# A change to a kernel

A Trainium2 kernel in raw Bass. Each change is traced through the code before it is run; then its result is given, and at the end why.

## The inputs

The reference program's inputs, by name, type and shape:

~~~text
x: float32 [1024, 512]
src: int32 [32768]
dst: int32 [32768]
L0_gnn_weight: float32 [512, 512]
L0_gnn_bias: float32 [512]
L0_ffn_Wg: float32 [512, 8]
L0_ffn_bg: float32 [8]
L0_ffn_W1: float32 [8, 512, 256]
L0_ffn_b1: float32 [8, 256]
L0_ffn_W2: float32 [8, 256, 512]
L0_ffn_b2: float32 [8, 512]
L0_ffn_Ws1: float32 [512, 256]
L0_ffn_bs1: float32 [256]
L0_ffn_Ws2: float32 [256, 512]
L0_ffn_bs2: float32 [512]
L1_gnn_weight: float32 [8, 512, 512]
L1_gnn_bias: float32 [512]
L1_ffn_weight: float32 [512, 512]
~~~

## The kernel

This version passes the check below. Parts that the changes do not touch are left out, as marked.

~~~python
from contextlib import ExitStack
import concourse.bass as bass
from concourse import mybir
F32 = mybir.dt.float32
F32R = mybir.dt.float32r
BF16 = mybir.dt.bfloat16
I32 = mybir.dt.int32
U32 = mybir.dt.uint32
ALU = mybir.AluOpType
ACT = mybir.ActivationFunctionType
AX_X = mybir.AxisListType.X
ABSMAX = bass.bass_isa.ReduceOp.absmax
MAX = bass.bass_isa.ReduceOp.max
P = 128
N = 1024
D = 512
NB = N // P
# ... lines 18 to 22 left out
NW = N // WD
SH = P // WD
SL = N // SH
# ... lines 26 to 28 left out
DPT = N // TILES
# ... lines 30 to 33 left out
NE = 9
F = 256
FB = F // P
# ... lines 37 to 39 left out
EXACT = 4096
HALVES = N // 512
XQ_FROM = (0, 1, 3, 5, 7, 8)
XQ_PARTS = len(XQ_FROM) - 1
ADDED_BY_DMA = 4
CK = 64 + NE
# ... lines 46 to 56 stand in the diff
          wc_in, bias1_in, wf_in, out):
    ctx = ExitStack()
    with ctx:
        base = (nc.sbuf_base + 31) // 32 * 32
        def at(name, shape, dt, offset):
            return nc.alloc_sbuf_tensor_at(name, shape, dt, offset=base + int(offset * KB))
        def sem(name):
            return ctx.enter_context(nc.semaphore(name))
        AT = at("AT", [P, NB, N], F32R, 0)
        xT_hi = at("xT_hi", [P, KD, N], F32R, 32)
        xT_lo = at("xT_lo", [P, KD, N], F32R, 48)
# ... lines 68 to 70 left out
        ident = at("ident", [P, P], F32, 204)
        identb = at("identb", [P, P], BF16, 204.5)
# ... lines 73 to 78 left out
        comb = at("comb", [P, NB, NE], F32, 205.5625)
        degs = at("degs", [P, 8, NB], F32, 205.875)
        b1T = at("b1T", [P, NE * FB], F32, 206.125)
        few = at("few", [P, 32], F32, 206.25)
        (mult_max, mult_max_all, w_amax, w_amax_all, w_scale, w_unscale, x_amax, x_amax_all) = \
# ... lines 84 to 90 left out
        bigflag = at("bigflag", [1, 1], I32, 206.375)
# ... lines 92 to 97 left out
        A = at("A", [P, NB, N], F32, U + 0)
        S = at("S", [P, NB, N], F32R, U + 64)
        B = at("B", [P, NB, N], BF16, U + 32)
        y = at("y", [P, NB, D], F32, U + 48)
        y_hi = at("y_hi", [P, NB, D], F32R, U + 0)
        y_lo = at("y_lo", [P, NB, D], F32R, U + 16)
# ... lines 104 to 118 left out
        tilemm_i = at("tilemm_i", [P, 2, 2], I32, 31.5)
        tilemm = at("tilemm", [P, 2, 2], F32, 31.5625)
        tileno = at("tileno", [P, 2, 2], F32, 31.625)
        off = at("off", [P, 4], F32, 31.6875)
# ... lines 123 to 129 stand in the diff
        sF = at("sF", [P, TILES], F32, U + 76)
        jT = at("jT", [P, TILES], F32, U + 77)
        oh_row = at("oh_row", [P, RING, 2, P], BF16, U + 64)
# ... lines 133 to 151 left out
        h_hi = [at(f"h_hi{i}", [P, FB, N], F32R, U + 48 + 16 * i) for i in range(2)]
        h_lo = [at(f"h_lo{i}", [P, FB, N], F32R, U + 56 + 16 * i) for i in range(2)]
        hrelu = at("hrelu", [P, 2, 512], F32, U + 80)
        combT = at("combT", [P, N], F32R, U + 84)
# ... lines 156 to 163 left out
        comb2 = at("comb2", [P, NB, NE], F32, U + 91.6875)
        gate_rows = at("gate_rows", [16, N], F32, U + 92)
# ... lines 166 to 176 left out
        xhT = at("xhT", [P, KD, N], F32, U + 32)
        xq = at("xq", [P, KD, N], BF16, U + 84)
# ... lines 179 to 183 left out
        bank = [ctx.enter_context(nc.psum_tensor(f"bank{i}", [P, 512], F32)) for i in range(8)]
# ... lines 185 to 189 left out
        bias0_ld = sem("bias0_ld")
# ... lines 191 to 208 left out
        oh_used = sem("oh_used")
        win_done = sem("win_done")
        win_kept = sem("win_kept")
# ... lines 212 to 220 stand in the diff
        dinv0_ready = sem("dinv0_ready")
        y_hi_ready = sem("y_hi_ready")
        y_lo_ready = sem("y_lo_ready")
# ... lines 224 to 256 left out
        moe_done = sem("moe_done")
        moe_added = sem("moe_added")
        spilled = sem("spilled")
        degmax_ready = sem("degmax_ready")
        big_all = sem("big_all")
        big_ready = sem("big_ready")
        deg1_done = sem("deg1_done")
        deg1_kept = sem("deg1_kept")
        deg1_pow = sem("deg1_pow")
        dinv1_ready = sem("dinv1_ready")
        b_zero = sem("b_zero")
# ... lines 268 to 270 left out
        xw_done = sem("xw_done")
        xw_taken = sem("xw_taken")
        prop_done = sem("prop_done")
        b_done = sem("b_done")
# ... lines 275 to 306 left out
        def _(sp):
            sp.dma_start(dst_i[:, :], dst_in).then_inc(edges_in, 16)
            sp.dma_start(src_i[:, :], src_in).then_inc(edges_in, 16)
            for m in range(NB):
                sp.dma_start(x[:, m, :], x_in[m * P:(m + 1) * P, :]).then_inc(x_ld[m], 16)
                if m == 1:
                    sp.dma_start(w0_raw[:, :, :], w0_in.rearrange("(k p) n -> p k n", p=P)).then_inc(w0_ld, 16)
            sp.dma_start(wg_raw[:, :, :], wg_in.rearrange("(k p) n -> p k n", p=P)).then_inc(small_ld, 16)
            sp.dma_start(bgb[:, :], bg_in.partition_broadcast(P)).then_inc(small_ld, 16)
            sp.dma_start(b1T[:, :], b1_in).then_inc(small_ld, 16)
            for n in range(2 * NB):
# ... lines 318 to 331 stand in the diff
            def refill(e, i):
                for k in range(2):
                    sp.wait_ge(whi_done[k], e + 1)
                    sp.wait_ge(wlo_done[k], e + 1)
                    load_expert(k, e + 2, i)
            refill(0, 0)
            sp.wait_ge(small_zero, 2)
            for r in range(3):
                sp.dma_start(b2_raw[32 * r:32 * r + NE, :], b2_in).then_inc(b2_ld, 16)
            with sp.Fori(0, 3) as t:
                refill(2 * t + 1, 1)
                refill(2 * t + 2, 0)
            sp.dma_start(wc_raw[:, :, :], wc_in[0].rearrange("(k p) n -> p k n", p=P)).then_inc(wc_ld, 16)
            def load_cheb(s):
                sp.wait_ge(wchi_done, s)
                sp.wait_ge(wclo_done, s)
                src = wc_in[s] if isinstance(s, int) else wc_in[bass.ds(s, 1), :, :].rearrange("e a b -> (e a) b")
                sp.dma_start(wc_raw[:, :, :], src.rearrange("(k p) n -> p k n", p=P)).then_inc(wc_ld, 16)
            load_cheb(1)
            for m in range(NB):
                sp.wait_ge(moe_added, (NE - 1) * NB + m + 1)
                sp.dma_start(x_spill[:, m, :], x[:, m, :]).then_inc(spilled, 16)
            with sp.Fori(2, KC) as s:
                load_cheb(s)
            sp.wait_ge(wchi_done, KC)
            sp.wait_ge(wclo_done, KC)
            sp.dma_start(wc_raw[:, :, :], wf_in.rearrange("(k p) n -> p k n", p=P)).then_inc(wc_ld, 16)
            sp.wait_ge(spilled, 16 * NB)
            sp.wait_ge(prop_done, (KC - 2) * NB)
            sp.dma_start(xr[:, :, :], x_spill).then_inc(x_back, 16)
            sp.dma_start(bias1[:, :], bias1_in.partition_broadcast(P)).then_inc(bias1_ld, 16)
            for m in range(ADDED_BY_DMA):
                sp.wait_ge(b_done, NB * (KC - 1) + m + 1)
                sp.dma_start(out[m * P:(m + 1) * P, :], b[1][:, m, :]).then_inc(residual_stored, 16)
            for m in range(ADDED_BY_DMA, NB):
                sp.wait_ge(out_ready, m - ADDED_BY_DMA + 1)
                sp.dma_start(out[m * P:(m + 1) * P, :], b[1][:, m, :]).then_inc(stored, 16)
            sp.wait_ge(residual_stored, 16 * ADDED_BY_DMA)
            sp.wait_ge(out_added, 16 * ADDED_BY_DMA)
            sp.wait_ge(stored, 16 * (NB - ADDED_BY_DMA))
        @block.gpsimd
        def _(pool):
            steps = [0]
            def link(ins):
                steps[0] += 1
                ins.then_inc(pool_step, 1)
                pool.wait_ge(pool_step, steps[0])
# ... lines 379 to 392 left out
            nc.gpsimd.memset(comb[:, :, NE - 1], 0.5).then_inc(consts, 1)
            nc.gpsimd.memset(onecol[:, :].bitcast(F32), 1.0).then_inc(consts, 1)
            pool.wait_ge(consts, 11)
            nc.gpsimd.tensor_copy(identb[:, :], ident[:, :]).then_inc(consts, 1)
            pool.wait_ge(path_ready, 1)
            other = pool.value_load(unsorted[0:1, 0:1], min_val=0, max_val=1)
            with pool.If(other > 0):
# ... lines 400 to 411 left out
            def ln_rows(i, m):
                pool.wait_ge(ln_var[i], m + 1)
                link(nc.gpsimd.tensor_scalar(veps[:, i, m:m + 1], meanvar[:, i, m, 1:2], EPS, None, ALU.add))
                link(nc.gpsimd.tensor_tensor(rstd[:, i, m:m + 1], veps[:, i, m:m + 1], nhalf[:, 0:1], ALU.pow))
                nc.gpsimd.tensor_scalar(shift[:, i, m:m + 1], meanvar[:, i, m, 0:1], rstd[:, i, m:m + 1], -1.0,
                                        ALU.mult, ALU.mult).then_inc(ln_rstd[i], 1)
            def split_lo(out_lo, raw, hi, done):
                nc.gpsimd.tensor_tensor(out_lo, raw, hi.bitcast(F32), ALU.subtract).then_inc(done, 1)
            def x_biased(m):
                pool.wait_ge(ln_norm[0], m + 1)
                nc.gpsimd.tensor_tensor(x[:, m, :], x[:, m, :], bias0[:, :], ALU.add).then_inc(xb_ready, 1)
            for m in range(NB):
# ... lines 424 to 437 stand in the diff
                split_lo(w_lo[i][k][:, :, :], w_raw[i][k][:, :, :], w_hi[i][k][:, :, :], wlo_done[k])
            for k in range(2):
                expert_lo(k, 0, 0)
            for m in range(NB):
                ln_rows(1, m)
            def hidden_lo(n, i, j):
                pool.wait_ge(hhi_done, n + 1)
                f, half = j % FB, j // FB
                cols = slice(half * 512, half * 512 + 512)
# ... lines 447 to 464 left out
            nc.gpsimd.tensor_tensor(comb_parts[:, :, 64:64 + NE], comb2[:, :, :], comb_parts[:, :, 0:NE].bitcast(F32),
                                    ALU.subtract).then_inc(comb_parts_ready, 1)
            pool.wait_ge(b2_hi_done, 1)
            pool.wait_ge(comb_parts_ready, 3)
            nc.gpsimd.tensor_tensor(b2_parts[32:32 + NE, :], b2_raw[32:32 + NE, :], b2_parts[32:32 + NE, :].bitcast(F32),
                                    ALU.subtract).then_inc(b2_ready, 1)
            pool.wait_ge(b2_ready, 1)
            with pool.Fori(0, 3) as t:
# ... lines 473 to 490 stand in the diff
            pool.wait_ge(x_back, 16)
            pool.wait_ge(bias1_ld, 16)
            def xr_biased(m):
                nc.gpsimd.tensor_tensor(xr[:, m, :], xr[:, m, :], bias1[:, :], ALU.add).then_inc(xr_ready, 1)
# ... lines 495 to 497 left out
            nc.gpsimd.partition_all_reduce(w_amax_all, w_amax, P, ABSMAX).then_inc(wamax_all, 1)
# ... lines 499 to 503 left out
            for m in range(ADDED_BY_DMA):
                pool.wait_ge(fp8_scaled, m + 1)
                nc.gpsimd.dma_start(out[m * P:(m + 1) * P, :], scaled_out[:, m, :], accum_op=ALU.add).then_inc(out_added, 16)
        @block.scalar
        def _(act):
# ... lines 509 to 524 left out
            def counted(g):
# ... lines 526 to 528 left out
                nc.scalar.activation(B[:, :, dsts], counts, ACT.Sign).then_inc(win_kept, 1)
                copy(A[:, :, dsts], counts, win_kept)
            def placed(k, banks):
                for q in range(2):
                    act.wait_ge(at_done, 2 * k + q + 1)
                    n = 2 * k + q
                    if n >= AT_RING:
                        act.wait_ge(at_placed[n % AT_RING], 16 * (n // AT_RING))
                    copy(at_stage[:, n % AT_RING, :], bank[banks[q]][:, :], at_kept)
# ... lines 538 to 547 stand in the diff
                    counted(2 * kt - 1)
                counted(2 * kt)
                if kt == NB - 1:
                    counted(NG - 1)
# ... lines 552 to 554 left out
                    copy(wg_hilo[:, :, 0:8], wg_raw[:, :, :], wg_hi_done)
                if kt == 1:
                    act.wait_ge(w0_split, 2)
# ... lines 558 to 573 stand in the diff
            for k in range(2):
                expert_hi(k, 0, 0, 0)
            for m in range(NB + 1):
                if m < NB:
# ... lines 578 to 580 left out
            def hidden(e, i, j):
                n = 4 * e + j
                act.wait_ge(h_done, n + 1)
                if not (isinstance(n, int) and n < 2):
# ... lines 585 to 591 left out
            def gate_copy(half):
                act.wait_ge(gate_done, half + 1)
                copy(gate_rows[:, half * 512:half * 512 + 512], bank[2 + half][0:16, :], gate_kept)
# ... lines 595 to 604 left out
            def moe_step(e, i, t, nxt=True, refill=True):
                if nxt:
# ... lines 607 to 609 left out
                    if isinstance(e, int) and e == 0:
                        act.wait_ge(comb_ready, 1)
                        act.wait_ge(small_zero, 2)
                        copy(comb_parts[:, :, 0:NE], comb[:, :, :], comb_parts_ready, scale=2.0)
                        copy(comb_parts[:, :, 32:32 + NE], comb[:, :, :], comb_parts_ready, scale=2.0)
                if refill:
                    act.wait_ge(h_done, 4 * (e + 1))
                    expert_hi(0, e + 2, i, t + 1)
                    act.wait_ge(moe_done, NB * (e + 1))
# ... lines 619 to 629 left out
            def cheb_hi(s, i):
                act.wait_ge(wc_ld, 16 * (s + 1))
                if not isinstance(s, int) or s >= 2:
                    act.wait_ge(xw_done, NB * (s - 1))
                copy(wc_hi[i][:, :, :], wc_raw[:, :, :], wchi_done)
            cheb_hi(0, 0)
            for m in range(NB + 1):
                if m < NB:
                    normalise(2, m, x[:, m, :])
                if m == NB - 1:
                    for half in range(HALVES):
                        act.wait_ge(deg_rows, half + 1)
# ... lines 642 to 649 stand in the diff
            act.wait_ge(dinv1_ready, 1)
            act.wait_ge(spilled, 16 * NB)
            for m in range(NB):
                scaled_hi(0, m, 0)
            with act.Fori(0, 3) as t:
                for j in range(2):
                    s = 2 * t + 1 + j
                    for m in range(NB):
                        scaled_hi(s, m, 1 - j)
                        if m == 0:
                            cheb_hi(s + 1, j)
# ... lines 661 to 665 left out
            for m in range(NB + 1):
                if m < NB:
                    act.wait_ge(b_done, NB * (KC - 1) + m + 1)
# ... lines 669 to 691 left out
        def _(dve):
# ... lines 693 to 695 left out
            def link(ins):
                chain[1] += 1
                ins.then_inc(dve_step[chain[0]], 1)
                dve.wait_ge(dve_step[chain[0]], chain[1])
# ... lines 700 to 702 left out
            def turn_lo(i, m):
                dve.wait_ge(ln_hi[i], m + 1)
                cols = slice(m * P, (m + 1) * P)
                nc.vector.tensor_tensor(xT_lo[:, :, cols], bank[turn_bank(i, m)][:, :].rearrange("p (k n) -> p k n", k=KD),
                                        xT_hi[:, :, cols].bitcast(F32), ALU.subtract).then_inc(ln_lo[i], 1)
# ... lines 708 to 713 left out
            nc.vector.scalar_tensor_tensor(joint[:, :], dst_i[:, :], float(SH), shi_i[:, :], ALU.mult, ALU.add).then_inc(idx_rows, 1)
# ... lines 715 to 726 left out
            nc.vector.tensor_tensor(rel[:, :].rearrange("p (t h) -> p t h", h=2), turned[:, 0, :, :],
                                    tbase[:, :].rearrange("p (t h) -> p t h", h=2), ALU.subtract).then_inc(idx_kept, 1)
# ... lines 729 to 731 left out
            nc.vector.tensor_scalar(unsorted[:, :], offall[:, :], 0.0, None, ALU.is_gt).then_inc(path_ready, 1)
# ... lines 733 to 745 left out
            def w0_low():
                dve.wait_ge(w0_split, 1)
                nc.vector.tensor_tensor(w0_lo[:, :, :], w0_raw[:, :, :], w0_hi[:, :, :].bitcast(F32), ALU.subtract).then_inc(w0_split, 1)
            group(0).then_inc(first_rows, 1)
            first_stats(0)
            def sorted_path():
                dve.wait_ge(first_rows, 1)
                nc.vector.engine_nop().then_inc(oh_ready, 1)
# ... lines 754 to 765 left out
            def general_path():
# ... lines 767 to 772 left out
                for c in range(2):
                    nc.vector.tensor_scalar(diag[:, c, :], ident[:, :], pairmm[:, c:c + 1], None, ALU.mult).then_inc(diag_ready, 1)
# ... lines 775 to 783 left out
                link(nc.vector.tensor_tensor(wcol[:, 3:4], wcol[:, 1:2], wcol[:, 2:3], ALU.subtract))
                nc.vector.tensor_scalar(wcol[:, 3:4], wcol[:, 3:4], 1.0, None, ALU.max).then_inc(wcol_ready, 1)
                dve.wait_ge(tab_rows, 1)
                link(nc.vector.tensor_copy(tabf[:, :], bank[3][0:1, 0:NW + 1]))
                nc.vector.tensor_copy(tab[:, 0:NW + 1], tabf[:, :]).then_inc(tab_ready, 1)
                nc.vector.tensor_tensor(tab[:, NW + 1:2 * NW + 1], bank[3][0:1, P:P + NW], tabf[:, 0:NW], ALU.subtract).then_inc(tab_ready, 1)
                dve.wait_ge(tab_ready, 2)
                for kt in range(NB):
                    for w in range(2 * WG * kt, 2 * WG * (kt + 1)):
# ... lines 793 to 795 left out
                        with dve.Fori(first, after) as v:
                            dve.wait_ge(oh_used, v + 1)
                            slot = v & (RING - 1)
                            for h in range(2):
                                tile = (v + shift) * 2 + h
                                nc.vector.tensor_scalar(oh_row[:, bass.ds(slot, 1), h, :], iotab[:, :].rearrange("p (a n) -> p a n", a=1),
                                                        wbase[:, w:w + 1], jT[:, bass.ds(tile, 1)], ALU.add, ALU.is_equal)
# ... lines 803 to 813 left out
            with dve.If(other < 1):
                new_chain()
                sorted_path()
            with dve.Else():
                new_chain()
# ... lines 819 to 836 stand in the diff
                    dve.wait_ge(xb_ready, m + 1)
                    nc.vector.scalar_tensor_tensor(x[:, m, :], bank[GCN_BANKS[m % 4]][:, :], degs[:, DINV0, m:m + 1], x[:, m, :],
                                                   ALU.mult, ALU.add).then_inc(gcn_kept, 1)
# ... lines 840 to 843 left out
            def hidden_hi(n, i, j):
                dve.wait_ge(relu_done, n + 1)
                f, half = j % FB, j // FB
                nc.vector.tensor_copy(h_hi[i][:, f, half * 512:half * 512 + 512], hrelu[:, j % 2, :]).then_inc(hhi_done, 1)
# ... lines 848 to 851 left out
            link(nc.vector.tensor_tensor(gate[:, :, :], logits[:, :, 0:8],
                                         bgb[:, :].rearrange("p (o n) -> p o n", o=1).broadcast_to([P, NB, 8]), ALU.add))
            last = nc.vector.tensor_tensor(gate[:, :, :], logits[:, :, 8:16], gate[:, :, :], ALU.add)
            link(last)
            for m in range(NB):
                last = nc.vector.max(top8[:, m, :], gate[:, m, :])
            link(last)
            for m in range(NB):
                last = nc.vector.max_index(top8i[:, m, :], top8[:, m, :], gate[:, m, :])
            nc.vector.tensor_tensor(pair[:, 0, :], top8[:, :, 1], top8[:, :, 0], ALU.subtract).then_inc(topdiff, 1)
            link(nc.vector.engine_nop())
# ... lines 863 to 865 left out
            link(nc.vector.tensor_scalar(pair[:, 2, :], pair[:, 1, :], 1.0, None, ALU.add))
            link(nc.vector.reciprocal(pair[:, 3, :], pair[:, 2, :]))
            link(nc.vector.tensor_tensor(pair[:, 4, :], pair[:, 1, :], pair[:, 3, :], ALU.mult))
            for m in range(NB):
                nc.vector.tensor_scalar(sel1[:, m, :], iota8[:, :], topi[:, m, 0:1], pair[:, 3, m:m + 1], ALU.is_equal, ALU.mult)
                last = nc.vector.tensor_scalar(sel2[:, m, :], iota8[:, :], topi[:, m, 1:2], pair[:, 4, m:m + 1], ALU.is_equal, ALU.mult)
            link(last)
            nc.vector.tensor_tensor(comb[:, :, 0:8], sel1[:, :, :], sel2[:, :, :], ALU.add).then_inc(comb_ready, 1)
            dve.wait_ge(comb_ready, 1)
            nc.vector.tensor_scalar(comb2[:, :, :], comb[:, :, :], 2.0, None, ALU.mult).then_inc(comb2_ready, 1)
            for j in range(4):
                hidden_hi(4 + j, 1, j)
            def expert_added(e, m):
                dve.wait_ge(moe_done, NB * e + m + 1)
                if isinstance(e, int):
# ... lines 881 to 887 stand in the diff
                if max_of_AT:
                    for n in range(AT_RING):
                        dve.wait_ge(at_placed[n], 16 * 2 * NB // AT_RING)
# ... lines 891 to 903 stand in the diff
                expert_added(0, m)
            with dve.Fori(0, 3) as t:
# ... lines 906 to 919 stand in the diff
                dve.wait_ge(xw_done, NB * s + m + 1)
                nc.vector.tensor_tensor(b[i][:, m, :], bank[m % 4][:, :], b[i][:, m, :], ALU.subtract).then_inc(xw_taken, 1)
            def propagate(s, m, i, factor, banks=4):
                dve.wait_ge(prop_done, NB * (s - 1) + m + 1)
                dve.wait_ge(xw_taken, NB * s + m + 1)
                return nc.vector.scalar_tensor_tensor(b[i][:, m, :], bank[4 + m % banks][:, :], degs[:, factor, m:m + 1], b[i][:, m, :],
                                                      ALU.mult, ALU.add).then_inc(b_done, 1)
            def scaled_lo(s, m, i):
# ... lines 928 to 949 stand in the diff
                for m in range(NB):
                    propagate(s, m, i, M2_DINV1)
                    if m + 2 < NB:
                        take_xw(s, m + 2, i)
                    if m:
                        scaled_lo(s, m - 1, i)
                scaled_lo(s, NB - 1, i)
            dve.wait_ge(b_zero, 1)
# ... lines 958 to 960 left out
            def round_pair(pair_no, stages, outs, values, tmp, done, ready, ready_count):
                for stage_no in stages:
                    for c in range(2):
                        v, (exps, mags, sums) = values[c], tmp[c]
# ... lines 965 to 971 left out
                        if stage_no == 1:
                            op = nc.vector.tensor_scalar(mags[:, :, :], exps[:, :, :], 2.0 ** -6, MAGIC, ALU.max, ALU.mult)
                        if stage_no == 2:
                            op = nc.vector.scalar_tensor_tensor(sums[:, :, :], v, -FP8_MAX, mags[:, :, :], ALU.max, ALU.add)
                        if stage_no == 3:
                            op = nc.vector.scalar_tensor_tensor(outs[c], sums[:, :, :], 256.0 * MAGIC + FP8_MAX, mags[:, :, :],
                                                                ALU.min, ALU.subtract)
                        op.then_inc(done if stage_no == 3 else round_step, 1)
            def scale_of(amax_all, scale, guarded):
                link(nc.vector.tensor_scalar(guarded, amax_all, 1e-12, None, ALU.max))
                link(nc.vector.reciprocal(scale, guarded))
                return nc.vector.tensor_scalar(scale, scale, FP8_MAX, None, ALU.mult)
# ... lines 984 to 1003 left out
            def x_magics(c):
# ... lines 1005 to 1008 left out
                nc.vector.tensor_scalar(mags, exps, 2.0 ** -6, MAGIC, ALU.max, ALU.mult).then_inc(x_step, 1)
            def x_plus(c):
                cols, (_, mags, sums) = x_part(c)
                dve.wait_ge(x_step, x_steps[1, c])
                nc.vector.scalar_tensor_tensor(sums, xhT[:, :, cols], -FP8_MAX, mags, ALU.max, ALU.add).then_inc(x_step, 1)
# ... lines 1014 to 1019 left out
            def add_x(m):
                dve.wait_ge(xw_taken, NB * S7 + m + 1)
                dve.wait_ge(xr_ready, m + 1)
                nc.vector.tensor_tensor(b[1][:, m, :], b[1][:, m, :], xr[:, m, :], ALU.add).then_inc(x_added, 1)
# ... lines 1024 to 1030 left out
            for m in range(NB + 1):
                if m < NB:
                    dve.wait_ge(x_added, m + 1)
                    propagate(S7, m, 1, NEG_DINV1, banks=2)
                    dve.wait_ge(b_done, NB * S7 + m + 1)
# ... lines 1036 to 1042 left out
                if m == NB - 1:
                    dve.wait_ge(b_done, NB * S7 + NB)
# ... lines 1045 to 1049 left out
                if m == NB - 1:
                    nc.vector.tensor_reduce(last_ends[:, 1:2], b[1][:, m, :], AX_X, ALU.min).then_inc(last_range, 1)
# ... lines 1052 to 1063 left out
            nc.vector.tensor_scalar(x_scale, x_scale, FP8_MAX, None, ALU.mult).then_inc(xscale_ready, 1)
            dve.wait_ge(xscale_ready, 1)
            link(nc.vector.reciprocal(x_unscale, x_scale))
            nc.vector.tensor_tensor(out_scale, x_unscale, w_unscale, ALU.mult).then_inc(xscale_ready, 1)
# ... lines 1068 to 1078 left out
            for m in range(ADDED_BY_DMA, NB):
                dve.wait_ge(fp8_done, m + 1)
                nc.vector.scalar_tensor_tensor(b[1][:, m, :], bank[m][:, :], out_scale, b[1][:, m, :],
                                               ALU.mult, ALU.add).then_inc(out_ready, 1)
        @block.tensor
        def _(pe):
            def mm(out_ap, lhsT, rhs, start, stop):
                return nc.tensor.matmul(out_ap, lhsT, rhs, start=start, stop=stop)
            def product(out_ap, terms):
                for n, (a, c) in enumerate(terms):
                    last = mm(out_ap, a, c, n == 0, n == len(terms) - 1)
                return last
# ... lines 1091 to 1112 left out
            nc.tensor.transpose(bank[3][0:1, 0:P], off[:, 0:1], ident[:, :]).then_inc(off_row, 1)
            def y_block(m):
# ... lines 1115 to 1120 left out
                product(bank[3][:, :], x_times(w0_hi, w0_lo, m)).then_inc(y_done, 1)
            def turn_counts(k, banks):
                pe.wait_ge(win_kept, 4 * k + 4)
                if k:
                    pe.wait_ge(at_kept, 2 * k)
                for h in range(NB):
                    last = nc.tensor.transpose(bank[banks[h // 4]][:, (h % 4) * P:(h % 4 + 1) * P], A[:, h, k * P:(k + 1) * P], ident[:, :])
                    if h % 4 == 3:
                        last.then_inc(at_done, 1)
# ... lines 1130 to 1157 left out
            def general_path():
                pe.wait_ge(slow_consts, 7)
                pe.wait_ge(diag_ready, 2)
                mm(bank[3][0:NW, 0:2 * PAIRS], ones_w[:, :], diag[:, :, :], True, True).then_inc(pair_rows, 1)
                pe.wait_ge(wcol_ready, 1)
                mm(bank[3][0:1, 0:NW + 1], wcol[:, 3:4], tri[:, :], True, True)
                mm(bank[3][0:1, P:P + NW], wcol[:, 2:3], ident[0:NW, 0:NW], True, True).then_inc(tab_rows, 1)
                pe.wait_ge(tab_ready, 2)
                for kt in range(NB):
                    for g in (2 * kt, 2 * kt + 1):
                        if g >= 3:
                            pe.wait_ge(win_kept, 2 * (g - 2))
                        for q in range(WG):
                            w = g * WG + q
                            sums = bank[g % 3][:, q * SL:(q + 1) * SL]
                            mm(sums, zerob[:, :], iotab[:, :], True, False)
                            first = pe.value_load(tab[0:1, w:w + 1], min_val=0, max_val=NW * PAIRS)
                            after = pe.value_load(tab[0:1, w + 1:w + 2], min_val=1, max_val=NW * PAIRS)
                            with pe.Fori(first, after) as v:
                                pe.wait_ge(oh_ready, v + 1)
                                slot = v & (RING - 1)
                                for h in range(2):
                                    last = mm(sums, oh_col[:, bass.ds(slot, 1), h, :], oh_row[:, bass.ds(slot, 1), h, :], False, False)
                                last.then_inc(oh_used, 1)
                            last = mm(sums, zerob[:, :], iotab[:, :], False, True)
# ... lines 1183 to 1187 left out
            with pe.If(other < 1):
                sorted_path()
            with pe.Else():
# ... lines 1191 to 1214 stand in the diff
                pe.wait_ge(s_ready, k + 1)
                pe.wait_ge(y_hi_ready, k + 1)
                pe.wait_ge(y_lo_ready, k + 1)
                for m in range(4):
# ... lines 1219 to 1226 stand in the diff
                    last = gcn_terms(k, m)
                last.then_inc(gcn_done, 1)
                turn(1, m - 4)
            def hidden_part(i, j):
                f, half = j % FB, j // FB
                cols, fs = slice(half * 512, half * 512 + 512), slice(f * P, (f + 1) * P)
# ... lines 1233 to 1237 left out
                product(bank[j][:, :], t).then_inc(h_done, 1)
# ... lines 1239 to 1244 left out
            def gate_logits(half):
                cols = slice(half * 512, half * 512 + 512)
                for k in range(KD):
                    mm(bank[2 + half][0:16, :], wg_hilo[:, k, :], xT_hi[:, k, cols], k == 0, False)
                    last = mm(bank[2 + half][0:8, :], wg_hilo[:, k, 0:8], xT_lo[:, k, cols], False, k == KD - 1)
                last.then_inc(gate_done, 1)
            def expert_out(e, i, last=False):
                pe.wait_ge(whi_done[1], e + 1)
                pe.wait_ge(wlo_done[1], e + 1)
                for m in range(NB):
                    if m % 4 == 0:
                        pe.wait_ge(hlo_done, 4 * e + 2 + m // 2)
                    if isinstance(e, int) and e == 0:
                        if m == 0:
                            pe.wait_ge(comb_ready, 1)
# ... lines 1260 to 1266 stand in the diff
                        t.append((h_hi[i][:, f, rows], w_hi[i][1][:, f, :]))
                        t.append((h_hi[i][:, f, rows], w_lo[i][1][:, f, :]))
# ... lines 1269 to 1275 stand in the diff
            pe.wait_ge(wg_split, 1)
            pe.wait_ge(ln_lo[1], 4)
            gate_logits(0)
# ... lines 1279 to 1293 left out
            for m in range(NB):
                last = nc.tensor.transpose(bank[4][:, 16 * m:16 * m + 16], gate_rows[:, m * P:(m + 1) * P], ident[0:16, 0:16])
# ... lines 1296 to 1305 left out
            for g in range(2):
                for m in range(4 * g, 4 * g + 4):
                    last = nc.tensor.transpose(bank[6 + g][0:CK, (m % 4) * P:(m % 4 + 1) * P], comb_parts[:, m, :].bitcast(F32), ident[:, :])
                last.then_inc(combT_done, 1)
# ... lines 1310 to 1315 stand in the diff
                if m == 0:
                    pe.wait_ge(wchi_done, s + 1)
# ... lines 1318 to 1324 stand in the diff
                product(bank[m % 4][:, :], x_times(wc_hi[i], wc_lo[i], m)).then_inc(xw_done, 1)
            def prop(s, m, i, cast, banks):
                pe.wait_ge(clo_done, NB * s)
                if m >= banks:
                    pe.wait_ge(b_done, NB * s + m - banks + 1)
                rows = slice(m * P, (m + 1) * P)
                t = [(cast(AT[:, k, rows]), cast(part[:, k, :])) for k in range(NB) for part in (c_hi[i], c_lo[i])]
                product(bank[4 + m % banks][:, :], t).then_inc(prop_done, 1)
# ... lines 1333 to 1344 stand in the diff
                    last = nc.tensor.transpose(bank[4][:, m:m + 1], deg_row[:, m * P:(m + 1) * P], ident[0:1, 0:1])
                last.then_inc(deg1_done, 1)
                for m in range(1, NB):
                    xw(0, m, 0)
                pe.wait_ge(deg1_kept, 1)
                def step(s, i, final=False):
                    xw(s, 0, i)
                    xw(s, 1, i)
                    for m in range(NB):
                        prop(s, m, 1 - i, cast, 2 if final else 4)
                        if m + 2 < NB:
                            xw(s, m + 2, i)
                        if final and m >= 2:
                            turn(3, m - 2)
                with pe.Fori(0, 3) as t:
                    for j in range(2):
                        step(2 * t + 1 + j, 1 - j)
# ... lines 1362 to 1371 stand in the diff
            turn(3, NB - 1)
            pe.wait_ge(wq_ready, KD)
            for m in range(NB):
                if m in XQ_FROM:
                    pe.wait_ge(xq_ready, XQ_FROM.index(m) + 1)
                product(bank[m][:, :], [(xq[:, k, m * P:(m + 1) * P], wq[:, k, :]) for k in range(KD)]).then_inc(fp8_done, 1)
def kernel(x, src, dst, L0_gnn_weight, L0_gnn_bias, L0_ffn_Wg, L0_ffn_bg, L0_ffn_W1, L0_ffn_b1,
# ... lines 1379 to 1384 left out
    arrays = {
# ... lines 1386 to 1393 left out
        "b1_in": np.concatenate([rows(L0_ffn_b1), rows(L0_ffn_bs1)[None]]).reshape(NE * FB, P).T,
# ... lines 1395 to 1403 left out
    out = nc.dram_tensor("out", [N, D], F32, kind="ExternalOutput").ap()
# ... lines 1405 to 1407 left out
~~~

## The check

Each version is built for the chip and then run in the instruction-level simulator with its race detector on. The run must end, and the outputs must be finite and agree with the reference within bounds. A version can fail by a data race, a semaphore race, a deadlock, NaN or inf, wrong values, a read of memory that it has not written, or a refusal by the build. The simulator fills memory that was never written with NaN and refuses most reads of bytes that still belong to an earlier tile.

## Change 1, to the kernel above

~~~diff
--- before.py
+++ after.py
@@ -46,11 +46,16 @@
 KB = 1024
 ROWSUM, DEG0, DINV0, DEG1, DINV1, M2_DINV1, NEG_DINV1, DEG_POS = range(8)
 MAGIC = 1.5 * 2.0 ** 20
+LAST_BANKS = 6
 GCN_BANKS = (0, 3, 4, 5)
-SUM_BANKS = ((1, 2), (6, 7))
+BT_BANKS = (1, 2, 6, 7)
 AT_BANKS = (6, 7)
 LAST_AT_BANKS = (4, 5)
 AT_RING = 4
+def out_bank(e, m):
+    if isinstance(e, int) and e == NE - 1:
+        return (4, 5, 0, 1, 2, 3)[m % LAST_BANKS]
+    return 4 + m % 2
 def turn_bank(i, m):
     return (4 if i == 0 else 6) + m % 2
 def build(nc, x_in, src_in, dst_in, w0_in, bias0_in, wg_in, bg_in, w1_in, b1_in, w2_in, b2_in,
@@ -123,7 +128,6 @@
         offall = at("offall", [1, 1], F32, 31.75)
         unsorted = at("unsorted", [1, 1], I32, 31.8125)
         bias0 = at("bias0", [P, D], F32, U + 112)
-        rowsum1 = at("rowsum1", [P, NB], F32, 206.4375)
         at_stage = at("at_stage", [P, AT_RING, 512], F32, U + 96)
         oh_rows = [at(f"oh_rows{i}", [P, TG // 2, RC, 2], BF16, U + 64 + 6 * i) for i in range(3)]
         oh_cols = [at(f"oh_cols{i}", [P, TG // 2, SL, 2], BF16, U + 82 + 4 * i) for i in range(3)]
@@ -212,9 +216,8 @@
         at_done = sem("at_done")
         at_kept = sem("at_kept")
         at_placed = [sem(f"at_placed{i}") for i in range(AT_RING)]
-        sums_done = sem("sums_done")
-        s_left = sem("s_left")
-        s_right = sem("s_right")
+        bt_done = sem("bt_done")
+        s_rows = sem("s_rows")
         s_ready = sem("s_ready")
         y_done = sem("y_done")
         y_kept = sem("y_kept")
@@ -318,14 +321,14 @@
                 sp.wait_ge(at_kept, n + 1)
                 sp.dma_start(AT[:, n // 2, 512 * (n % 2):512 * (n % 2) + 512].bitcast(F32), at_stage[:, n % AT_RING, :])\
                     .then_inc(at_placed[n % AT_RING], 16)
-            for i in range(AT_RING):
-                sp.wait_ge(at_placed[i], 16 * 2 * NB // AT_RING)
             def load_expert(k, e, i):
                 w = (w1_in, w2_in)[k]
                 src = w[e] if isinstance(e, int) else w[bass.ds(e, 1), :, :].rearrange("e a b -> (e a) b")
                 sp.dma_start(w_raw[i][k][:, :, :], src.rearrange("(k p) n -> p k n", p=P)).then_inc(raw_ld[k][i], 16)
             sp.wait_ge(y_done, NB)
             sp.dma_start(bias0[:, :], bias0_in.partition_broadcast(P)).then_inc(bias0_ld, 16)
+            for i in range(AT_RING):
+                sp.wait_ge(at_placed[i], 16 * 2 * NB // AT_RING)
             for e in range(2):
                 for k in range(2):
                     load_expert(k, e, e)
@@ -424,14 +427,14 @@
                 ln_rows(0, m)
             pool.wait_ge(wg_hi_done, 1)
             split_lo(wg_hilo[:, :, 8:16], wg_raw[:, :, :], wg_hilo[:, :, 0:8], wg_split)
-            pool.wait_ge(bias0_ld, 16)
-            for m in range(NB):
-                pool.wait_ge(s_left, m + 1)
-                pool.wait_ge(s_right, m + 1)
+            for m in range(NB):
+                pool.wait_ge(s_rows, m + 1)
                 d = S[:, m, m * P:(m + 1) * P]
-                link(nc.gpsimd.tensor_scalar(degs[:, DEG0, m:m + 1], degs[:, ROWSUM, m:m + 1], rowsum1[:, m:m + 1], 1.0, ALU.add, ALU.add))
+                link(nc.gpsimd.tensor_scalar(degs[:, DEG0, m:m + 1], degs[:, ROWSUM, m:m + 1], 1.0, None, ALU.add))
                 nc.gpsimd.tensor_tensor(degs[:, DINV0, m:m + 1], degs[:, DEG0, m:m + 1], nhalf[:, 0:1], ALU.pow).then_inc(dinv0_ready, 1)
                 nc.gpsimd.tensor_tensor(d, d.bitcast(F32), ident[:, :], ALU.add).then_inc(s_ready, 1)
+            pool.wait_ge(bias0_ld, 16)
+            for m in range(NB):
                 x_biased(m)
             def expert_lo(k, e, i):
                 pool.wait_ge(whi_done[k], e + 1)
@@ -473,18 +476,18 @@
                 moe_step(2 * t + 1, 1)
                 moe_step(2 * t + 2, 0)
             moe_step(7, 1, refill=False)
-            pool.wait_ge(degmax_ready, 1)
-            nc.gpsimd.partition_all_reduce(mult_max_all, mult_max, P, MAX).then_inc(big_all, 1)
             def cheb_lo(s, i):
                 pool.wait_ge(wchi_done, s + 1)
                 split_lo(wc_lo[i][:, :, :], wc_raw[:, :, :], wc_hi[i][:, :, :], wclo_done)
             cheb_lo(0, 0)
             for m in range(NB):
                 ln_rows(2, m)
-            nc.gpsimd.memset(b[1][:, :, :], 0.0).then_inc(b_zero, 1)
             pool.wait_ge(deg1_kept, 1)
             nc.gpsimd.tensor_tensor(degs[:, DINV1, :], degs[:, DEG1, :], nhalf[:, :], ALU.pow).then_inc(deg1_pow, 1)
+            pool.wait_ge(dinv1_ready, 1)
             cheb_lo(1, 1)
+            pool.wait_ge(moe_done, NE * NB)
+            nc.gpsimd.memset(b[1][:, :, :], 0.0).then_inc(b_zero, 1)
             with pool.Fori(0, 3) as t:
                 for i in range(2):
                     cheb_lo(2 * t + i + 2, i)
@@ -538,10 +541,6 @@
             def y_copy(m):
                 act.wait_ge(y_done, m + 1)
                 copy(y[:, m, :], bank[3][:, :], y_kept)
-            def s_columns(m):
-                act.wait_ge(sums_done, 2 * m + 1)
-                nc.scalar.activation(S[:, m, 0:512], bank[SUM_BANKS[m % 2][0]][:, :], ACT.Sign,
-                                     accum_out=degs[:, ROWSUM, m:m + 1]).then_inc(s_left, 1)
             for kt in range(NB):
                 normalise(0, kt, x[:, kt, :])
                 if kt:
@@ -558,16 +557,12 @@
                 if kt:
                     placed(kt - 1, AT_BANKS)
                     y_copy(kt - 1)
-            s_columns(0)
+            placed(NB - 1, LAST_AT_BANKS)
             y_copy(NB - 1)
-            placed(NB - 1, LAST_AT_BANKS)
-            s_columns(1)
             act.wait_ge(y_kept, NB)
             for m in range(NB):
                 act.wait_ge(dinv0_ready, m + 1)
                 copy(y_hi[:, m, :], y[:, m, :], y_hi_ready, scale=degs[:, DINV0, m:m + 1])
-                if m + 2 < NB:
-                    s_columns(m + 2)
             def expert_hi(k, e, i, e_half):
                 act.wait_ge(raw_ld[k][i], 16 * (e_half + 1))
                 copy(w_hi[i][k][:, :, :], w_raw[i][k][:, :, :], whi_done[k])
@@ -642,8 +637,7 @@
                         copy(deg_row[:, half * 512:half * 512 + 512], bank[2 + half][0:1, :], deg_rows_kept)
                 if m:
                     turn_hi(2, m - 1)
-                if m == NB - 2:
-                    cheb_hi(1, 1)
+            cheb_hi(1, 1)
             def scaled_hi(s, m, i):
                 act.wait_ge(b_done, NB * s + m + 1)
                 copy(c_hi[i][:, m, :], b[i][:, m, :], chi_done, scale=degs[:, DINV1, m:m + 1])
@@ -819,18 +813,15 @@
                 general_path()
             new_chain()
             turn_lo(0, NB - 1)
-            def s_columns(m):
-                dve.wait_ge(sums_done, 2 * m + 2)
-                nc.vector.scalar_tensor_tensor(S[:, m, 512:N], bank[SUM_BANKS[m % 2][1]][:, :], 1.0, B[:, m, 512:N], ALU.min, ALU.max,
-                                               accum_out=rowsum1[:, m:m + 1]).then_inc(s_right, 1)
-            s_columns(0)
-            s_columns(1)
-            for m in range(NB):
-                dve.wait_ge(y_hi_ready, m + 1)
-                nc.vector.scalar_tensor_tensor(y_lo[:, m, :], y[:, m, :], degs[:, DINV0, m:m + 1], y_hi[:, m, :].bitcast(F32),
-                                               ALU.mult, ALU.subtract).then_inc(y_lo_ready, 1)
-                if m + 2 < NB:
-                    s_columns(m + 2)
+            for m in range(NB + 1):
+                if m < NB:
+                    dve.wait_ge(bt_done, m + 1)
+                    nc.vector.scalar_tensor_tensor(S[:, m, :], B[:, m, :], 1.0, bank[BT_BANKS[m % 4]][:, :].bitcast(BF16), ALU.mult, ALU.max,
+                                                   accum_out=degs[:, ROWSUM, m:m + 1]).then_inc(s_rows, 1)
+                if m:
+                    dve.wait_ge(y_hi_ready, m)
+                    nc.vector.scalar_tensor_tensor(y_lo[:, m - 1, :], y[:, m - 1, :], degs[:, DINV0, m - 1:m], y_hi[:, m - 1, :].bitcast(F32),
+                                                   ALU.mult, ALU.subtract).then_inc(y_lo_ready, 1)
             for m in range(NB + 2):
                 if m < NB:
                     dve.wait_ge(gcn_done, m + 1)
@@ -881,7 +872,7 @@
                     weight = comb[:, m, e:e + 1]
                 else:
                     weight = comb[:, m, bass.ds(e, 1)]
-                nc.vector.scalar_tensor_tensor(x[:, m, :], bank[4 + m % 2][:, :], weight, x[:, m, :], ALU.mult, ALU.add).then_inc(moe_added, 1)
+                nc.vector.scalar_tensor_tensor(x[:, m, :], bank[out_bank(e, m)][:, :], weight, x[:, m, :], ALU.mult, ALU.add).then_inc(moe_added, 1)
             def block_max(m):
                 return nc.vector.tensor_reduce(block_maxs[:, m:m + 1], AT[:, m, :].bitcast(F32), AX_X, ALU.max)
             def moe_step(e, i, max_of_AT=False):
@@ -891,13 +882,11 @@
                 for j in range(4):
                     hidden_hi(4 * (e + 1) + j, 1 - i, j)
                     if max_of_AT:
-                        for n in ((0, 1), (2, 3), (4,), (5,))[j]:
+                        for n in ((0, 1), (2, 3), (4, 5), (6,))[j]:
                             block_max(n)
                 for m in range(NB):
                     expert_added(e, m)
-                    if max_of_AT and m == 3:
-                        block_max(6)
-                    if max_of_AT and m == 5:
+                    if max_of_AT and m == 1:
                         link(block_max(7))
                         nc.vector.tensor_reduce(mult_max, block_maxs, AX_X, ALU.max).then_inc(degmax_ready, 1)
             for m in range(NB):
@@ -906,14 +895,14 @@
                 moe_step(2 * t + 1, 1)
                 moe_step(2 * t + 2, 0)
             moe_step(7, 1, max_of_AT=True)
+            dve.wait_ge(big_all, 1)
+            link(nc.vector.tensor_reduce(mult_max_all[0:1, :], bank[7][0:1, 0:P], AX_X, ALU.max))
+            nc.vector.tensor_scalar(bigflag[0:1, 0:1], mult_max_all[0:1, :], float(EXACT), None, ALU.is_gt).then_inc(big_ready, 1)
             for m in range(NB + 2):
                 if m < NB:
                     expert_added(NE - 1, m)
                     dve.wait_ge(moe_added, (NE - 1) * NB + m + 1)
                     ln_stats(2, m, x[:, m, :])
-                if m == 3:
-                    dve.wait_ge(big_all, 1)
-                    nc.vector.tensor_scalar(bigflag[0:1, 0:1], mult_max_all[0:1, :], float(EXACT), None, ALU.is_gt).then_inc(big_ready, 1)
                 if m >= 2:
                     turn_lo(2, m - 2)
             def take_xw(s, m, i):
@@ -928,22 +917,25 @@
                 dve.wait_ge(chi_done, NB * s + m + 1)
                 nc.vector.scalar_tensor_tensor(c_lo[i][:, m, :], b[i][:, m, :], degs[:, DINV1, m:m + 1], c_hi[i][:, m, :].bitcast(F32),
                                                ALU.mult, ALU.subtract).then_inc(clo_done, 1)
-            dve.wait_ge(deg1_done, 1)
-            nc.vector.tensor_scalar(degs[:, DEG_POS, :], bank[4][:, 0:NB], 0.0, None, ALU.is_gt)
-            nc.vector.tensor_scalar(degs[:, DEG1, :], bank[4][:, 0:NB], 1e-30, None, ALU.max).then_inc(deg1_kept, 1)
-            dve.wait_ge(deg1_pow, 1)
-            link(nc.vector.tensor_tensor(degs[:, DINV1, :], degs[:, DINV1, :], degs[:, DEG_POS, :], ALU.mult))
-            nc.vector.tensor_scalar(degs[:, M2_DINV1, :], degs[:, DINV1, :], -2.0, None, ALU.mult)
-            nc.vector.tensor_scalar(degs[:, NEG_DINV1, :], degs[:, DINV1, :], -1.0, None, ALU.mult).then_inc(dinv1_ready, 1)
-            dve.wait_ge(dinv1_ready, 1)
-            for m in range(NB + 1):
-                if m < NB:
-                    dve.wait_ge(xw_done, m + 1)
-                    nc.vector.tensor_copy(b[0][:, m, :], bank[m % 4][:, :]).then_inc(b_done, 1)
-                    dve.wait_ge(b_done, m + 1)
-                    nc.vector.engine_nop().then_inc(xw_taken, 1)
-                if m:
+            def degrees():
+                dve.wait_ge(deg1_done, 1)
+                nc.vector.tensor_scalar(degs[:, DEG_POS, :], bank[4][:, 0:NB], 0.0, None, ALU.is_gt)
+                nc.vector.tensor_scalar(degs[:, DEG1, :], bank[4][:, 0:NB], 1e-30, None, ALU.max).then_inc(deg1_kept, 1)
+                dve.wait_ge(deg1_pow, 1)
+                link(nc.vector.tensor_tensor(degs[:, DINV1, :], degs[:, DINV1, :], degs[:, DEG_POS, :], ALU.mult))
+                nc.vector.tensor_scalar(degs[:, M2_DINV1, :], degs[:, DINV1, :], -2.0, None, ALU.mult)
+                nc.vector.tensor_scalar(degs[:, NEG_DINV1, :], degs[:, DINV1, :], -1.0, None, ALU.mult).then_inc(dinv1_ready, 1)
+                dve.wait_ge(dinv1_ready, 1)
+            for m in range(NB):
+                dve.wait_ge(xw_done, m + 1)
+                nc.vector.tensor_copy(b[0][:, m, :], bank[m % 4][:, :]).then_inc(b_done, 1)
+                dve.wait_ge(b_done, m + 1)
+                nc.vector.engine_nop().then_inc(xw_taken, 1)
+                if m == 0:
+                    degrees()
+                else:
                     scaled_lo(0, m - 1, 0)
+            scaled_lo(0, NB - 1, 0)
             def cheb_step(s, i):
                 take_xw(s, 0, i)
                 take_xw(s, 1, i)
@@ -1191,24 +1183,21 @@
                 general_path()
             pe.wait_ge(consts, 12)
             pe.wait_ge(win_kept, 2 * NG)
-            def both_ways(m):
-                if m >= 2:
-                    pe.wait_ge(s_left, m - 1)
-                    pe.wait_ge(s_right, m - 1)
-                for half in range(HALVES):
-                    sums = bank[SUM_BANKS[m % 2][half]][:, :]
-                    mm(sums, identb[:, :], B[:, m, half * 512:half * 512 + 512], True, False)
-                    for j in range(4):
-                        last = mm(sums[:, j * P:(j + 1) * P], B[:, 4 * half + j, m * P:(m + 1) * P], identb[:, :], False, j == 3)
-                    last.then_inc(sums_done, 1)
+            def turn_B(m):
+                if m >= 4:
+                    pe.wait_ge(s_rows, m - 3)
+                for j in range(NB):
+                    last = nc.tensor.transpose(bank[BT_BANKS[m % 4]][:, :].bitcast(BF16)[:, j * P:(j + 1) * P], B[:, j, m * P:(m + 1) * P], identb[:, :])
+                last.then_inc(bt_done, 1)
             def gcn_terms(k, m):
                 rows, sums = slice(m * P, (m + 1) * P), bank[GCN_BANKS[m % 4]][:, :]
                 mm(sums, S[:, k, rows], y_hi[:, k, :], k == 0, False)
                 return mm(sums, S[:, k, rows], y_lo[:, k, :], False, k == NB - 1)
-            both_ways(0)
+            turn_B(0)
+            turn_counts(NB - 1, LAST_AT_BANKS)
+            for m in range(1, 4):
+                turn_B(m)
             y_block(NB - 1)
-            turn_counts(NB - 1, LAST_AT_BANKS)
-            both_ways(1)
             pe.wait_ge(y_kept, NB)
             pe.wait_ge(at_kept, 2 * NB)
             for k in range(NB):
@@ -1219,8 +1208,8 @@
                     last = gcn_terms(k, m)
                     if k == NB - 1:
                         last.then_inc(gcn_done, 1)
-                if k + 2 < NB:
-                    both_ways(k + 2)
+                if k + 4 < NB:
+                    turn_B(k + 4)
             for m in range(4, NB):
                 pe.wait_ge(gcn_kept, m - 3)
                 for k in range(NB):
@@ -1260,7 +1249,7 @@
                         if m >= 2:
                             pe.wait_ge(moe_added, m - 1)
                     else:
-                        pe.wait_ge(moe_added, NB * e + m - 1)
+                        pe.wait_ge(moe_added, NB * e + (max(m - LAST_BANKS + 1, 0) if last else m - 1))
                     rows = slice(m * P, (m + 1) * P)
                     t = []
                     for f in range(FB):
@@ -1269,7 +1258,7 @@
                         t.append((h_lo[i][:, f, rows], w_hi[i][1][:, f, :]))
                     if last:
                         t.append((combT[0:CK, rows], b2_parts[0:CK, :]))
-                    product(bank[4 + m % 2][:, :], t).then_inc(moe_done, 1)
+                    product(bank[out_bank(e, m)][:, :], t).then_inc(moe_done, 1)
                     if last and m >= 2:
                         turn(2, m - 2)
             turn(1, 4)
@@ -1310,6 +1299,8 @@
             hidden(8, 0)
             expert_out(7, 1)
             pe.wait_ge(combT_kept, 2)
+            pe.wait_ge(degmax_ready, 1)
+            nc.tensor.transpose(bank[7][0:1, 0:P], mult_max, ident[:, :]).then_inc(big_all, 1)
             pe.wait_ge(b2_ready, 1)
             expert_out(8, 0, last=True)
             def xw(s, m, i):
@@ -1318,7 +1309,9 @@
                     pe.wait_ge(wclo_done, s + 1)
                 if isinstance(s, int) and s == 0:
                     pe.wait_ge(ln_lo[2], m + 1)
-                    if m >= 4:
+                    if m < 4:
+                        pe.wait_ge(moe_added, NE * NB - NB + m + 3)
+                    else:
                         pe.wait_ge(b_done, m - 3)
                 else:
                     pe.wait_ge(xw_taken, NB * s + m - 3)
@@ -1333,12 +1326,13 @@
             for n in range(AT_RING):
                 pe.wait_ge(at_placed[n], 16 * 2 * NB // AT_RING)
             def cheb(cast):
+                pe.wait_ge(moe_added, NE * NB - 2)
                 for half in range(HALVES):
                     product(bank[2 + half][0:2, :], [(cast(onecol[:, :]), cast(AT[:, k, half * 512:half * 512 + 512])) for k in range(NB)])\
                         .then_inc(deg_rows, 1)
                 turn(2, NB - 2)
+                xw(0, 0, 0)
                 turn(2, NB - 1)
-                xw(0, 0, 0)
                 pe.wait_ge(deg_rows_kept, 2)
                 pe.wait_ge(moe_added, NE * NB)
                 for m in range(NB):
@@ -1362,10 +1356,10 @@
                 step(KC - 1, 1, final=True)
             pe.wait_ge(big_ready, 1)
             big = pe.value_load(bigflag[0:1, 0:1], min_val=0, max_val=1)
-            with pe.If(big > 0):
+            with pe.If(big < 1):
+                cheb(lambda ap: ap)
+            with pe.Else():
                 cheb(lambda ap: ap.bitcast(F32))
-            with pe.Else():
-                cheb(lambda ap: ap)
             turn(3, NB - 2)
             pe.wait_ge(amax_spread, 1)
             nc.tensor.transpose(bank[0][:, 0:P], amax_wide[:, :], ident[:, :]).then_inc(amax_turned, 1)
~~~

### Trace

1. The diff in order.
   - Constants: LAST_BANKS, BT_BANKS (1,2,6,7) and out_bank are added, and SUM_BANKS goes. rowsum1 goes. Semaphores bt_done and s_rows replace sums_done, s_left and s_right.
   - SP: the at_placed waits move below the bias0 load.
   - Pool: DEG0 comes from ROWSUM alone. The bias0 wait moves down, the all-reduce goes, and b[1]'s memset moves behind moe_done.
   - ACT: s_columns goes, placed(7) comes before y_copy(7), and cheb_hi(1,1) moves after its loop.
   - DVE: S rows come from B and a bf16 view of PSUM. The block maxima shift, bigflag is read from bank 7, and degrees() sits in the b[0] loop.
   - PE: turn_B replaces both_ways. turn_counts(7) now precedes y_block(7). The last expert uses six banks, mult_max is transposed into bank 7, xw(0,0) comes before turn(2,7), and the If arms swap.

2. New operands. turn_B(m) writes eight bf16 [128,128] transposes into `bank[...].bitcast(BF16)`: 1024 × 2 = 2048 bytes, one bank. Each run is even and 4-byte aligned, and in and out are both bf16. DVE takes B from SBUF and one PSUM operand. S = max(B, Bᵀ) over 1024 columns with 0/1 values, so the accumulator is the whole row sum and ROWSUM + 1 is the old DEG0. This agrees in value.

3. Do turn_B's banks collide with older readers? Banks 1 and 2 held the counts, read by counted(); `pe.wait_ge(win_kept, 2 * NG)` stands before. Banks 6 and 7 were read by placed(6), up to at_kept 14. turn_B(2) and turn_B(3) follow turn_counts(7), which waits `at_kept, 2 * k` = 14. turn_B(4) reuses bank 1 after s_rows 1, and turn_B(7) reuses bank 7 after s_rows 4. All four are closed by these waits.

4. Cycle around S? DVE at m=0 needs bt_done 1; at m=1 it needs bt_done 2, then y_hi_ready 1. Pool needs s_rows 1 and gives dinv0_ready 1. ACT needs y_kept 8, and y_block(7) on PE comes before the k loop. PE at k=0 needs s_ready 1, y_hi_ready 1 and y_lo_ready 1, all reachable with bt_done 4. At k=3 it issues turn_B(7), needing s_rows 4. No cycle appears.

5. The moved turn_counts(7) and banks 4 and 5. LAST_AT_BANKS = (4, 5): h=0..3 write bank 4, h=4..7 write bank 5. The banks' other user is the layer-0 turn: `turn_bank(0, m)` = 4 + m % 2, so m=6 uses bank 4 and m=7 bank 5. DVE reads it in turn_lo(0, 7), issued after the whole path (`new_chain()`, `turn_lo(0, NB - 1)`), and increments ln_lo[0] to 8. Does PE wait for that read before it writes bank 5?

6. The waits before the write are: consts 12 (Pool); win_kept 32 (ACT, counted(15)); inside turn_counts, `win_kept, 4 * k + 4` = 32 and `at_kept, 2 * k` = 14 (ACT, placed(6)). turn_B(0) waits for nothing. Counted(15) depends at most on DVE's one-hot rows, which DVE issues before turn_lo(0,7). at_kept 14 comes from ACT reading banks 6 and 7. ACT's own turn_hi may be ordered by its queue, but DVE's subtraction comes after ln_hi[0] 8, and no increment following it is in these waits.

7. What ordered it before the change? PE ran both_ways(0), y_block(7), turn_counts(7). y_block(7) multiplies `x_times(w0_hi, w0_lo, m)` with xT_lo columns 896..1023, exactly what turn_lo(0,7) writes, so it must wait for ln_lo[0] 8. Lines 1115 to 1120, where that wait would stand, are left out, but the data need is visible. y_block(6), in the path, needs only ln_lo[0] 7. With y_block(7) now behind turn_counts(7), that guard comes too late. PE's write of bank 5 and DVE's read of bank 5 are unordered. The left-out path lines could hold a wait for ln_lo[0] 8, but the printed ones do not. The Trainium skill (PSUM) says the chip does not arbitrate two engines on one bank and quadrant.

8. Bank 4 in the same call: turn_lo(0,6) was read before y_block(6) could use its columns, so bank 4 is closed. Only bank 5 is exposed.

9. Last expert's banks. m=0..7 use 4,5,0,1,2,3,4,5. hidden(8) filled banks 0..3. m=2 and 3 take banks 0 and 1 after `hlo_done` 34; m=4 and 5 take banks 2 and 3 after 36. m=6 waits moe_added 64+1 and m=7 64+2. Correct counts.

10. Bank 7 flag. The transpose follows combT_kept 2 and degmax_ready. DVE reads it after big_all, linked, before ln_stats(2,·). turn(2,1) into bank 7 needs normalised rows, derived from those statistics, so the read is ordered through DVE. degmax_ready comes from moe_step(7), which needs only expert_out(7), already issued; no deadlock.

11. Chebyshev start. Degree rows use banks 2 and 3 after moe_added 70, covering blocks 4 and 5. xw(0,0) into bank 0 waits 67, covering block 2; xw(0,3) waits 70. Bank 4's transposes wait 72. DVE's degrees() after xw_done 1 needs deg1_done, which PE issues before xw(0,1), and deg1_pow, which Pool gives before waiting dinv1_ready. cheb_lo(1,1) is not needed by step 0. The swapped arms invert the condition and both bodies, so they are equal. b[1]'s memset waits moe_done 72 and DVE waits b_zero. These close.

12. Remaining moves. SP's bias0 load waits y_done 8; U+112 is clear of at_stage (U+96 to U+104). Expert loads keep both waits. ACT's placed(7) before y_copy(7) matches PE's new order, and y_hi over A comes after placed(7), hence after PE read A.

13. Weighing: later hunks hold. The one opening is step 7: turn_counts(7) writes bank 5 with no printed wait covering turn_lo(0,7). It is reached early, on both paths. A race detector should report it as a data race; the doubt is the left-out path lines.

Verdict before the run: it fails with a data race (chance of passing: 30 in 100).

### Result

The version failed with a data race.

~~~text
PsumBankConflict: PSUM bank conflict (core 0): PE WRITE(bank5) and the earlier DVE READ(bank5) both use PSUM bank 5, partitions 0-31, and nothing orders them: the earlier instruction is DVE instruction #74 and engine PE is only synchronized with DVE instructions through #73.
Prior Instruction I-7139 : DVE TensorTensor wait:S[ln_hi0]>=8 out=[dt.float32r@xT_lo_51_set+896:[[4096, 128], [1024, 4], [1, 128]]] in=[dt.float32@bank5_set:[[512, 128], [1, 512]], dt.float32@xT_hi_50_set+896:[[4096, 128], [1024, 4], [1, 128]]] op=AluOpType.subtract  update:S[ln_lo0]++1
Current Instruction I-12211 :  PE Matmult out=[dt.float32@bank5_set:[[512, 128], [1, 128]]] in=[dt.float32@ident_54_set:[[128, 128], [1, 128]], dt.float32@A_72_set+4992:[[8192, 128], [1, 128]]] start_tensor_calc=True stop_tensor_calc=True is_transpose=True tile_size=(128, 128) tile_position=(0, 0) 
~~~

## Trying a fix

Step 7 found this fault. PE I-12211, the bank 5 transpose of `turn_counts(NB - 1, LAST_AT_BANKS)`, is ordered only through DVE #73, while DVE #74, I-7139, is `turn_lo(0, NB - 1)`, whose completion raises ln_lo0 to 8. The repair tried here makes PE wait for that count first.

~~~diff
--- before.py
+++ after.py
@@ -1195,4 +1195,5 @@
                 return mm(sums, S[:, k, rows], y_lo[:, k, :], False, k == NB - 1)
             turn_B(0)
+            pe.wait_ge(ln_lo[0], NB)
             turn_counts(NB - 1, LAST_AT_BANKS)
             for m in range(1, 4):
~~~

The eighth increment of ln_lo[0] comes with the completion of DVE's read, so the wait orders it before PE's write and keeps the new issue order. DVE issues `turn_lo(0, NB - 1)` before it waits for bt_done, and ACT's eighth ln_hi[0] likely comes in its loop before placed(7), so no cycle is expected. The remaining risk is a later fault in the rearranged Chebyshev start that this early race hid. Chance of passing: 85 in 100.

The patched version passed the check.

The pass confirms that PE's wait for `ln_lo[0]` 8 is enough and closes no cycle; the patched version was not run on a chip. It cures the fault. The wait also holds back the bank 4 transposes, so their possible overlap with `turn_lo(0, NB - 1)` is given up; inside `turn_counts`, ahead of h = 4, it would guard bank 5 alone. The forecast's place for ACT's eighth `ln_hi[0]` rests on left-out lines. No run tested the Chebyshev hunks alone.

## Why change 1 failed

The rule, from the Trainium skill's PSUM page: a PE write and a VectorE access to one bank and quadrant at once raise an error, and the read mostly gets wrong data. A chip would be harmed whenever the two overlap; how often is not run. Before the change, `y_block(NB - 1)` stood ahead of `turn_counts`, likely with the wait for the columns it reads in its left-out lines.

The trace in hindsight. The verdict before the run was right. Steps 5 to 7 decided it: they named the bank, the DVE read and the PE write, which the message confirms, and the moved `y_block(7)`, which the diff shows. Steps 7 and 8 rested on left-out waits inside `y_block`, and step 6 partly on left-out lines of the two paths. The message settles that the path that ran holds no wait covering that read; it says nothing of the other path. It also fits step 8, since it names bank 5 and not bank 4, which `turn_counts` writes first. Step 10 is false in one point: `degmax_ready` does not need `expert_out(7)` only. In `moe_step(7, 1, max_of_AT=True)` DVE raises it after `hidden_hi` for expert 8, so it needs `hidden(8, 0)` too. PE issues both before its wait for `degmax_ready`, so the step's conclusion stands. The later hunks, closed in steps 9 to 12, stay in the patched version, which passed.

To carry over. When PE work is moved ahead of a product whose input waits also covered another engine's last read of a PSUM bank, check that the moved write still has a wait for that read, bank by bank.
